# A change to a kernel

A Trainium2 kernel in raw Bass. Each change is traced through the code before it is run; then its result is given, and at the end why.

## The inputs

From the reference program:

~~~python
kernel_name = 'mk_adaln_d1_jaxref_r4_f8030c'
_drawn_inputs = setup_inputs
def setup_inputs(seed: int=0):
    np.random.seed(seed)
    _w = jnp.asarray
    def _L0_attn_setup():
        import jax, jax.numpy as jnp
        import numpy as np
        BATCH, SEQ, D_MODEL, D_STATE = (4, 1024, 512, 256)
        key = jax.random.key(seed)
        kx, kb, kc = jax.random.split(key, 3)
        x = jax.random.normal(kx, (BATCH, SEQ, D_MODEL), dtype=jnp.float32)
        B = jax.random.normal(kb, (D_STATE, D_MODEL), dtype=jnp.float32) * 0.01
        C = jax.random.normal(kc, (D_MODEL, D_STATE), dtype=jnp.float32) * 0.01
        D = jnp.zeros((D_MODEL,), dtype=jnp.float32)
        return {'x': x, 'B': B, 'C': C, 'D': D}
    _L0_attn_in = _L0_attn_setup()
    def _L0_ffn_setup():
        import jax, jax.numpy as jnp
        import numpy as np
        E = 8
        K = 2
        DIM = 512
        INTER = 352
        N_SHARED = 2
        STD = 0.02
        key = jax.random.key(seed)
        ks = jax.random.split(key, 9)
        B, S = (2, 512)
        return {'x': jax.random.normal(ks[0], (B, S, DIM), dtype=jnp.float32), 'gate_w': jax.random.normal(ks[1], (E, DIM), dtype=jnp.float32) * STD, 'router_bias': jnp.zeros((E,), dtype=jnp.float32), 'W1': jax.random.normal(ks[2], (E, DIM, INTER), dtype=jnp.float32) * STD, 'W3': jax.random.normal(ks[3], (E, DIM, INTER), dtype=jnp.float32) * STD, 'W2': jax.random.normal(ks[4], (E, INTER, DIM), dtype=jnp.float32) * STD, 'sw1': jax.random.normal(ks[5], (N_SHARED * INTER, DIM), dtype=jnp.float32) * STD, 'sw3': jax.random.normal(ks[6], (N_SHARED * INTER, DIM), dtype=jnp.float32) * STD, 'sw2': jax.random.normal(ks[7], (DIM, N_SHARED * INTER), dtype=jnp.float32) * STD}
    _L0_ffn_in = _L0_ffn_setup()
    _L0_c = _w((lambda *s: np.random.randn(*s).astype(np.float32) * 0.05)(1, 512))
    _L0_wmod = _w((lambda *s: np.random.randn(*s).astype(np.float32) * 0.05)(512, 6 * 512) * 512 ** (-0.5))
    _d = {'L0_attn_x': _L0_attn_in['x'], 'L0_attn_B': _L0_attn_in['B'], 'L0_attn_C': _L0_attn_in['C'], 'L0_attn_D': _L0_attn_in['D'], 'L0_ffn_gate_w': _L0_ffn_in['gate_w'], 'L0_ffn_router_bias': _L0_ffn_in['router_bias'], 'L0_ffn_W1': _L0_ffn_in['W1'], 'L0_ffn_W3': _L0_ffn_in['W3'], 'L0_ffn_W2': _L0_ffn_in['W2'], 'L0_ffn_sw1': _L0_ffn_in['sw1'], 'L0_ffn_sw3': _L0_ffn_in['sw3'], 'L0_ffn_sw2': _L0_ffn_in['sw2'], 'L0_c': _L0_c, 'L0_wmod': _L0_wmod}
    _x0 = _d['L0_attn_x']
    _d['L0_attn_x'] = jax.random.normal(jax.random.fold_in(jax.random.key(seed), 1), (1, 2048, 512), dtype=_x0.dtype)
    del _x0
    return _d
def setup_inputs(seed=0):
    import zlib
    import numpy as np
    out = dict(_drawn_inputs(seed))
    spreads = {'L0_attn_D': (0.0, 0.325), 'L0_ffn_router_bias': (0.0, 0.8)}
    factors = {'L0_attn_B': 6.532,
     'L0_attn_C': 6.521,
     'L0_ffn_gate_w': 8.0,
     'L0_ffn_W1': 7.96,
     'L0_ffn_W3': 7.806,
     'L0_ffn_W2': 7.794,
     'L0_ffn_sw1': 3.999,
     'L0_ffn_sw3': 3.911,
     'L0_ffn_sw2': 3.904}
    for name, (base, spread) in spreads.items():
        noise = np.random.default_rng([zlib.crc32(name.encode()), seed]).standard_normal(out[name].shape)
        drawn = base * np.exp(spread * noise) if base else spread * noise
        out[name] = jnp.asarray(drawn.astype(out[name].dtype))
    for name, factor in factors.items():
        out[name] = (out[name] * factor).astype(out[name].dtype)
    return out
~~~

## The kernel

This version passes the check below. Parts that the changes do not touch are left out, as marked.

~~~python
from contextlib import ExitStack
import concourse.bass as bass
from concourse import mybir
F32 = mybir.dt.float32
F32R = mybir.dt.float32r
BF16 = mybir.dt.bfloat16
I32 = mybir.dt.int32
U32 = mybir.dt.uint32
ALU = mybir.AluOpType
ACT = mybir.ActivationFunctionType
AX = mybir.AxisListType
P = 128
T, D, N, F, E = 2048, 512, 256, 352, 8
KD, KN = D // P, N // P
NT = T // P
NP = NT // 2
# ... lines 17 to 19 left out
WSZ = KD * UP + KF * D
WDN = KD * UP
PIECES = [(0, WDN // 2), (WDN // 2, WDN), (WDN, WSZ)]
NW = len(PIECES)
SMAX = 2 * T // P + E
SMIN = 2 * T // P
R = T + P
# ... lines 27 to 30 left out
CB = 2
NB = 2 * CB
# ... lines 33 to 45 left out
TB_FIN = TB_ORDER + E + 2
TB_ITERS = TB_FIN + E + 2
TB_JEND = TB_ITERS + 1
TB_PAR = TB_ITERS + 2
TBW = TB_PAR + E + 4
def build(nc, x, ccol, wmod, bt, ct, dvec, gwt, rb, w_all, consts, out):
# ... lines 52 to 57 stand in the diff
        def sem(name):
            return ctx.enter_context(nc.semaphore(name))
        bank = [ctx.enter_context(nc.psum_tensor(f"bank{i}", [P, 512], F32)) for i in range(8)]
        cst = sb("cst", [P, CW])
        def const(name):
            return cst[:, COL[name][0]:COL[name][1]]
# ... lines 64 to 66 left out
        x_all = sb("x_all", [P, NT, D])
# ... lines 68 to 70 left out
        mods = sb("mods", [P, 6, D])
        a12 = sb("a12", [P, 2, D])
        bhi = sb("bhi", [P, KD, N], F32R)
        blo = sb("blo", [P, KD, N], F32R)
        chi = sb("chi", [P, KN, D], F32R)
        clo = sb("clo", [P, KN, D], F32R)
# ... lines 77 to 84 left out
        zrow = sb("zrow", [P, D])
        tbuf = sb("tbuf", [P, 2, D])
        tmpa = sb("tmpa", [P, 2, D])
        h2 = sb("h2", [P, 2, D])
# ... lines 89 to 93 left out
        xtf = sb("xtf", [P, 2, D])
# ... lines 95 to 117 left out
        idxb = sb("idxb", [P, 2 * NB], U32)
# ... lines 119 to 136 left out
        xah, xal = sb("xah", [P, 2, D], F32R), sb("xal", [P, 2, D], F32R)
        xbh = thi[:, :, :].rearrange("p a b -> p (a b)").rearrange("p (b d) -> p b d", b=2)
        xbl = tlo[:, :, :].rearrange("p a b -> p (a b)").rearrange("p (b d) -> p b d", b=2)
        s1 = sb("s1", [P, F])
        sign5 = sb("sign5", [P, D])
# ... lines 142 to 145 left out
        xin = h2
        ybuf = tmpa
        hrow = [mods[:, 0:2, :], tmpa[:, :, :]]
        rowb = [raw[:, 2 * t * D:2 * t * D + 2 * D].rearrange("p (k d) -> p k d", k=2) for t in range(NB)]
# ... lines 150 to 153 left out
        ring = [x_all[:, r:r + KD, :] for r in (NT // 2, NT // 2 + KD, KD)]
# ... lines 155 to 161 left out
        l_w0 = [sem(f"l_w0{k}") for k in range(NW)]
# ... lines 163 to 188 left out
        s_stp = sem("s_stp")
        s_tanh = sem("s_tanh")
        s_shi = sem("s_shi")
        s_slo = sem("s_slo")
        s_xa, s_xb, s_xd = sem("s_xa"), sem("s_xb"), sem("s_xd")
        s_at = sem("s_at")
        s_x1 = sem("s_x1")
        s_u = sem("s_u")
# ... lines 197 to 202 stand in the diff
        s_rt = sem("s_rt")
        s_hrow = [sem("s_hrow"), sem("s_hrow_last")]
        s_w2g = sem("s_w2g")
        s_scat, s_scat2 = sem("s_scat"), sem("s_scat2")
        s_rank = sem("s_rank")
        s_row, s_tab = sem("s_row"), sem("s_tab")
        s_pad = sem("s_pad")
        w_hi, w_raw, w_ready = [sem(f"w_hi{k}") for k in range(NW)], sem("w_raw"), sem("w_ready")
        q = {}
        for sec in "ASC":
            for n in ("xt", "xhi", "xlo", "up", "silu", "g", "gt", "ghi", "glo", "dn", "y", "idx"):
                q[sec, n] = sem(f"{n}_{sec}")
            q[sec, "xin"] = [sem(f"xin{j}_{sec}") for j in range(2)]
            q[sec, "ydma"] = [sem(f"ydma{j}_{sec}") for j in range(2)]
# ... lines 217 to 219 left out
        s_brow = [sem(f"s_brow{t}") for t in range(NB)]
# ... lines 221 to 224 left out
        def iterations(eng, body, first=0):
            for it in range(first, 5):
                body(it, it, it)
            with eng.Fori(5, NP) as it:
# ... lines 229 to 232 left out
        def value(eng, v):
            if isinstance(v, int):
                return v
            at[0] += 1
            reg = eng.alloc_register(f"value{at[0]}")
            eng.reg_mov(reg, v)
            return reg
        def of_slot_a(w, w_a, k):
            a, b = PIECES[k]
            if k < NW - 1:
                h = KD // (NW - 1)
                return w_a[:, h * k:h * k + h, E:UPA], raw[:, a:b].rearrange("p (k c) -> p k c", c=UP)
            return w[:, SH + a:SH + b], raw[:, a:b]
        def pairs_of_b(eng):
            return eng.value_load(ti[0:1, TB_ITERS:TB_ITERS + 1], min_val=NP - 2, max_val=SMAX // 2 - 2) + 2
        def h2_bank(lo, j):
            return bank[(6, 4)[j]] if lo > NP else bank[4 + j]
        def live(lag, lo, hi):
# ... lines 251 to 256 stand in the diff
                    step(i, j, None, "B")
            iters = known()
# ... lines 259 to 267 stand in the diff
                    step(iters + c, j, c, "C")
            if not unrolled:
                with eng.Fori(first, NP - 1) as c:
                    for j in range(2):
                        step(iters + c, j, c, "C")
            for j in range(2):
                step(iters + (NP - 1), j, NP - 1, "C")
            return iters
        @block.sync
        def _(sp):
# ... lines 278 to 294 left out
            sp.dma_start(dbc, dvec.to_broadcast([P, D])).then_inc(l_attn, 16)
# ... lines 296 to 309 left out
            sp.dma_start(ys[SMIN * P:, :].rearrange("(s p) d -> p s d", p=P),
                         zrow[:, :].unsqueeze(1).to_broadcast([P, SMAX - SMIN, D])).then_inc(s_pad, 16)
            sp.dma_start(xs[E * R:, :], zrow[:, :]).then_inc(s_pad, 16)
            sp.dma_start(xs[0:E * R, :].rearrange("(e r) d -> r e d", r=R)[0:P],
                         zrow[:, :].unsqueeze(1).to_broadcast([P, E, D])).then_inc(s_pad, 16)
            sp.wait_ge(s_mod, 6)
            for g in range(2, 4):
                tiles(g)
            def load(src, j, row):
                sp.dma_start(xin[:, j, :], src[bass.ds(row, P), :]).then_inc(q["S", "xin"][j], 16)
# ... lines 320 to 331 stand in the diff
                    rows_of_pair(NP - 1, 0)
                elif routes(lo, hi):
                    p = it - 4
                    left = value(sp, p * 64)
                    sp.wait_ge(s_nat, p * 16 + 16)
# ... lines 337 to 342 stand in the diff
                    sp.dma_start(hs[bass.ds(p * 2 * P, 2 * P), :].rearrange("(b p) d -> p b d", p=P),
                                 h2[:, :, :]).then_inc(s_nat, 16)
            sp.wait_ge(s_a12, 3)
            sp.wait_ge(s_colT, 1)
# ... lines 347 to 357 stand in the diff
                sp.wait_ge(q["S", "y"], s * 2 + (j + 1))
                sp.dma_start(ys[bass.ds(s * (2 * P) + j * P, P), :], ybuf[:, j, :]).then_inc(q["S", "ydma"][j], 16)
            def store_out(c, j):
                sp.wait_ge(s_c4, (c - CB) * 2 + (j + 1))
                sp.dma_start(out[bass.ds(c * (2 * P) + j * P, P), :], ybuf[:, j, :]).then_inc(q["C", "ydma"][j], 16)
            def store_first(t):
# ... lines 364 to 378 stand in the diff
            next_b(0, 0)
            next_b(0, 1)
            store_y(0, 0)
            with sp.Fori(1, iters - 2) as s:
                for j in range(2):
                    next_b(s, j)
# ... lines 385 to 401 stand in the diff
                        store_first(m // 2)
            for c in (NP - 2, NP - 1):
                for j in range(2):
                    store_out(c, j)
            for j in range(2):
                sp.wait_ge(q["C", "ydma"][j], 16 * (NP - CB))
            sp.wait_ge(s_bout, 16 * NB)
        @block.gpsimd
        def _(pool):
# ... lines 411 to 415 left out
            def fetch_raw(row):
                pool.dma_start(raw[:, :], w_all[bass.ds(row * P, P), :], max_dma_last_dim=2176).then_inc(w_raw, 16)
            def fetch(row, off, pieces=range(NW)):
                for k in pieces:
                    a, b = PIECES[k]
                    pool.dma_start(whi[:, bass.ds(off + (SH + a), b - a)], w_all[bass.ds(row * P, P), a:b],
                                   max_dma_last_dim=8192).then_inc(w_hi[k], 16)
            def load(n, row, off, used):
                fetch_raw(row)
                pool.wait_ge(q["S", "up"], used)
                fetch(row, off, (0, 1))
                pool.wait_ge(s_bidx, 1)
                low(n, off, (0, 1))
                pool.wait_ge(q["S", "dn"], used)
                fetch(row, off, (2,))
                low(n, off, (2,))
# ... lines 432 to 435 left out
            def low(n, off, pieces=range(NW)):
                raw_there, hi_there = value(pool, n * 16), value(pool, n * 16)
                for k in pieces:
# ... lines 439 to 443 left out
                    pool.tensor_tensor(wlo[:, bass.ds(off + (SH + a), b - a)], raw[:, a:b],
                                       whi[:, bass.ds(off + (SH + a), b - a)].bitcast(F32),
# ... lines 446 to 451 left out
            def with_d(p):
# ... lines 453 to 456 left out
                xp = x_all[:, bass.ds(p * 2, 2), :]
# ... lines 458 to 472 left out
            def body(it, lo, hi):
                if lo == 2:
                    times_d(1)
                if live(2, lo, hi):
# ... lines 477 to 483 left out
                if live(0, lo, hi):
# ... lines 485 to 488 left out
                if lo > 2 and live(0, lo, hi):
                    times_d(it)
                    with_d(it)
                if lo == hi == 3:
                    pool.wait_ge(w_ready, NW)
                    fetch_raw(SHARED_B)
                    fetch(SHARED_B, WSZ)
                if lo in (NP, NP + 1):
                    pool.wait_ge(s_h2, (lo - 2) * 2 + 2)
                    low(1, WSZ, [[0, 1], [2]][lo - NP])
# ... lines 499 to 505 stand in the diff
                    if isinstance(p, int) and p == NP - 1:
                        landed = 16 * (NP - 1)
                    pool.wait_ge(s_fold, 1)
                    pool.wait_ge(s_hrow[last], landed)
                    pool.wait_ge(s_rt, known)
                    for j in range(2):
                        for k in range(2):
                            pool.indirect_dma_start(
                                xs[:, :], bass.IndirectOffsetOnAxis(ap=idx4[last][:, 2 * j + k:2 * j + k + 1], axis=0),
                                hrow[last][:, j, :], None).then_inc(s_scat2 if last else s_scat, 16)
                if lo == NP + 2:
                    hi_part(0, lambda: pool.wait_ge(q["A", "up"], NT))
# ... lines 518 to 550 left out
            pool.wait_ge(l_w0[NW - 1], 16)
            down_a = raw[:, WDN:WSZ].rearrange("p (m d) -> p m d", d=D)
            pool.tensor_tensor(down_a, down_a, mods[:, 5, :].unsqueeze(1).to_broadcast([P, KF, D]),
# ... lines 554 to 557 left out
            def table(at, low_, high_):
                return pool.value_load(ti[0:1, bass.ds(at, 1)], min_val=low_, max_val=high_)
            def table(at, low_, high_):
                return pool.value_load(ti[0:1, bass.ds(at, 1)], min_val=low_, max_val=high_)
# ... lines 562 to 564 left out
            pool.wait_ge(w_ready, 3 * NW)
            load(3, table(TB_ORDER + 1, 0, E), WSZ, NB)
            with pool.Fori(3, jend) as n:
                row = table(n + (TB_ORDER - 1), 0, E)
                fin = table(n + (TB_FIN - 2), NB, SMAX + NB)
                off = table(n + (TB_PAR + 1), 0, WSZ)
                pool.wait_ge(w_ready, (n + 1) * NW)
                load(n + 1, row, off, fin)
            iters = pairs_of_b(pool)
            stored, split = value(pool, iters * 16), value(pool, (jend + 1) * NW)
# ... lines 575 to 578 left out
            def gather(c, j):
                m = (c - CB) * 2 + j
                known, used = value(pool, m * 2 + 2), value(pool, m - 1)
                pool.wait_ge(s_tab, 1)
                pool.wait_ge(q["C", "idx"], known)
                if not (isinstance(c, int) and c == CB):
                    pool.wait_ge(s_c2, used)
                for k, dst in ((0, tbuf), (1, xtf)):
                    pool.indirect_dma_start(dst[:, j, :], None, ys[:, :],
                                            bass.IndirectOffsetOnAxis(ap=idx[j][k][:, :], axis=0)
                                            ).then_inc(s_gath[j], 16)
            def gather_first(t, k):
                pool.wait_ge(s_bidx, 1)
                pool.indirect_dma_start(rowb[t][:, k, :], None, ys[:, :],
                                        bass.IndirectOffsetOnAxis(ap=idxb[:, 2 * t + k:2 * t + k + 1], axis=0)
                                        ).then_inc(s_brow[t], 16)
            for j in range(2):
                gather(CB, j)
            for c in range(CB + 1, NP):
                for j in range(2):
                    gather(c, j)
                    n = (c - CB - 1) * 2 + j
                    if n == 0:
                        gather_first(0, 0)
                    if n + 1 < 2 * NB:
                        gather_first((n + 1) // 2, (n + 1) % 2)
# ... lines 605 to 616 stand in the diff
                n = p * 2 + (j + 1)
                act.wait_ge(q["A", "up"], n)
                if lo > 3 or j:
                    act.wait_ge(q["A", "g"], p * 2 + j)
                act.activation(s1[:, :], bank[2][:, E:E + F], ACT.Silu).then_inc(q["A", "silu"], 1)
                act.activation(lg[:, bass.ds(p * 2 + j, 1), :].rearrange("p a e -> p (a e)"), bank[2][:, 0:E],
                               ACT.Copy).then_inc(s_lg, 1)
# ... lines 624 to 630 stand in the diff
                    act.wait_ge(q["A", "dn"], p * 2 + j)
                act.activation(gth[:, :], bank[4 + j][:, 0:FP], ACT.Copy).then_inc(q["A", "ghi"], 1)
            def scores(p):
                act.wait_ge(s_lg, p * 2 + 2)
                act.activation(sc[:, bass.ds(p * 2, 2), :], lg[:, bass.ds(p * 2, 2), :],
                               ACT.Sigmoid).then_inc(s_sc, 1)
            def first_weights(k):
                a, b = PIECES[k]
                act.wait_ge(l_w0[k], 16)
                if k == NW - 1:
                    act.wait_ge(s_w2g, 1)
                act.activation(*of_slot_a(whi, whi_a, k), ACT.Copy).then_inc(s_w0, 1)
            def turned(p, lo):
                act.wait_ge(s_tT, p + 1)
                if lo > 1:
                    act.wait_ge(s_stp, p)
# ... lines 647 to 650 left out
            def normalise(it):
# ... lines 652 to 654 left out
                for j in range(2):
                    xt = x_all[:, bass.ds(it * 2 + j, 1), :].rearrange("p a d -> p (a d)")
                    act.activation(tbuf[:, j, :], xt, ACT.Identity, bias=nm1[:, j:j + 1],
                                   scale=rs1[:, j:j + 1]).then_inc(s_t, 1)
            def states(p, lo):
                act.wait_ge(s_stp, p + 1)
# ... lines 661 to 671 left out
            def body(it, lo, hi):
                if live(1, lo, hi):
                    turned(it - 1, lo)
                if live(3, lo, hi):
# ... lines 676 to 683 left out
                if live(1, lo, hi):
                    states(it - 1, lo)
                if live(0, lo, hi):
                    normalise(it)
                if live(3, lo, hi):
# ... lines 689 to 721 left out
            def result(i, j):
                act.wait_ge(q["S", "dn"], i * 2 + (j + 1))
                if isinstance(i, int) and i == CB:
                    act.wait_ge(s_scat, 64 * (NP - 1))
                    act.wait_ge(s_scat2, 64)
                else:
                    act.wait_ge(q["S", "ydma"][j], (i - CB) * 16)
# ... lines 729 to 749 stand in the diff
                else:
                    act.wait_ge(q["S", "dn"], i * 2 + j)
                act.activation(gth[:, :], bank[4][:, 0:FP], ACT.Copy).then_inc(q["S", "ghi"], 1)
                if (sec == "S" and not (isinstance(i, int) and i + j == CB)) or (sec == "C" and isinstance(c, int) and c + j == CB):
                    result(i - 1 + j, 1 - j)
# ... lines 755 to 757 left out
            steps(act, step, known)
        @block.tensor
        def _(pe):
            def product(dst, pairs):
                n = len(pairs)
                for m, (ah, al, bh, bl) in enumerate(pairs):
                    pe.matmul(dst, ah, bh, start=(m == 0), stop=False)
                    pe.matmul(dst, ah, bl, start=False, stop=False)
                    mm = pe.matmul(dst, al, bh, start=False, stop=(m == n - 1))
# ... lines 767 to 783 left out
                    for k in range(KD):
                        mm = pe.matmul(bank[5][:, n:n + 1], btr[:, k, n * P:(n + 1) * P],
                                       cols[:, 0, k:k + 1], start=(k == 0), stop=(k == KD - 1))
                mm.then_inc(s_bsaT, 1)
            def transposes(dst, src):
# ... lines 789 to 797 stand in the diff
                        pe.wait_ge(w_ready, there[m // (KD // 2)])
                    for h in range(2):
                        if sec == "A":
                            w, n = m * UPA + h * (E + F), F + (1 - h) * E
                        else:
                            w, n = off + (SH + m * UP + h * F), F
                        wh, wl = whi[:, bass.ds(w, n)], wlo[:, bass.ds(w, n)]
                        dst = bank[2 + h][:, 0:n]
                        pe.matmul(dst, xh[:, j, a], wh, start=(m == 0), stop=False)
                        pe.matmul(dst, xh[:, j, a], wl, start=False, stop=False)
                        mm = pe.matmul(dst, xl[:, j, a], wh, start=False, stop=(m == KD - 1))
                mm.then_inc(q[sec, "up"], 1)
            def down(sec, i, j, off, to, there=None):
                pe.wait_ge(q[sec, "glo"], i * 2 + (j + 1))
                if there:
                    pe.wait_ge(w_ready, there)
                for m in range(KF):
                    a = slice(m * P, (m + 1) * P)
                    w = off + (SH + WDN + m * D)
                    wh, wl = whi[:, bass.ds(w, D)], wlo[:, bass.ds(w, D)]
                    dst = bank[to + j][:, :]
                    pe.matmul(dst, gth[:, a], wh, start=(m == 0), stop=False)
                    pe.matmul(dst, gth[:, a], wl, start=False, stop=False)
                    mm = pe.matmul(dst, gtl[:, a], wh, start=False, stop=(m == KF - 1))
                mm.then_inc(q[sec, "dn"], 1)
            def turn_g(dst):
                for m in range(KF):
# ... lines 825 to 831 stand in the diff
                if lo > 1:
                    pe.wait_ge(s_tlo, p * 2)
                if lo > 3:
                    pe.wait_ge(q["A", "g"], (p - 3) * 2 + 2)
                    pe.wait_ge(s_lg, (p - 3) * 2 + 2)
# ... lines 837 to 839 left out
            def states(p, lo):
# ... lines 841 to 848 left out
                mm.then_inc(s_stp, 1)
# ... lines 850 to 872 left out
            def body(it, lo, hi):
                if live(1, lo, hi):
                    turn_t(it - 1, lo)
                if live(3, lo, hi) and lo < NP + 2:
                    p = it - 3
                    pe.wait_ge(s_h2, p * 2 + 2)
                    if lo > NP:
                        pe.wait_ge(s_tanh, NP * 2)
                        pe.wait_ge(q["A", "xlo"], p * 2 - 1)
                        pe.wait_ge(q["A", "glo"], p * 2 - 1)
                    elif lo > 3:
# ... lines 884 to 889 left out
                    mm.then_inc(s_h2T, 1)
                if live(2, lo, hi):
                    attention(it - 2, lo)
                if live(3, lo, hi):
                    if lo == hi == 3:
                        pe.wait_ge(w_ready, NW - 1)
                        pe.wait_ge(s_gwl, 1)
                    if live(1, lo, hi):
# ... lines 898 to 901 left out
                    up("A", it - 3, 0, 0)
                if live(2, lo, hi):
                    pe.wait_ge(s_x1, (it - 2) * 2 + 2)
                if live(4, lo, hi):
                    last_tile(it - 4, lo)
                if live(3, lo, hi):
                    pe.wait_ge(q["A", "xlo" if lo > NP else "xhi"], (it - 3) * 2 + 2)
                    pe.wait_ge(q["A", "g"], (it - 3) * 2 + 1)
                    turn_g(bank[4]).then_inc(q["A", "gt"], 1)
                if live(1, lo, hi):
                    states(it - 1, lo)
                if live(3, lo, hi):
                    pe.wait_ge(s_lg, (it - 3) * 2 + 1)
                    up("A", it - 3, 1, 0)
                if lo == NP + 1:
                    pe.wait_ge(s_h2, NT)
                    pe.wait_ge(q["A", "xlo"], NT - 2)
                    pe.wait_ge(q["A", "glo"], NT - 3)
                    for j in range(2):
                        mm = transposes(h2_bank(lo, j), h2[:, j, :])
# ... lines 922 to 928 stand in the diff
                        pe.wait_ge(q["A", "y"], (it - 4) * 2 + 1)
                    if lo == hi == 3:
                        pe.wait_ge(w_ready, NW)
                    down("A", p, 0, 0, 0)
                    pe.wait_ge(q["A", "g"], p * 2 + 2)
# ... lines 934 to 962 left out
            need_up = [pe.alloc_register(f"need_up{k}") for k in range(2)]
            need_dn = [pe.alloc_register(f"need_dn{j}") for j in range(2)]
            def look_up(n, j):
                pe.reg_mov(off_b[j], pe.value_load(ti[0:1, bass.ds(n + TB_OFF, 1)], min_val=0, max_val=WSZ))
                need = pe.value_load(ti[0:1, bass.ds(n + TB_NEED, 1)], min_val=2 * NW, max_val=NW * (E + 2))
                for k in range(2):
                    pe.reg_mov(need_up[k], need + (k + 1))
# ... lines 970 to 1001 stand in the diff
                        if CB * 2 >= i * 2 + j - 2 > 0:
                            pe.wait_ge(s_by, i * 2 + j - 2)
                        elif i * 2 + j - 2 > 0:
                            pe.wait_ge(q["S", "y"], i * 2 + j - 2 - NB)
                    elif c is None or isinstance(c, int) and (c - CB) * 2 + j <= 2:
                        pe.wait_ge(q["S", "y"], i * 2 + (j - 2 - NB))
                    else:
                        pe.wait_ge(q["C", "y"], c * 2 + (j - 2 - NB))
                    down("S", i - 1 + j, 1 - j, before, 5, 2 * NW if before is WSZ else need_dn[1 - j])
                if sec == "B" and i + j == CB:
                    pe.wait_ge(s_tab, 1)
                    look_up(0, 0)
                elif sec == "S":
                    look_up(i * 2 + (j + 1 - NB), 1 - j)
                elif sec == "C" and isinstance(c, int) and c + j == CB:
                    pe.reg_mov(off_b[1], off_b[0])
                    pe.reg_mov(need_dn[1], need_dn[0])
                if first:
# ... lines 1020 to 1022 left out
            iters = steps(pe, step, lambda: pairs_of_b(pe))
            pe.wait_ge(q["C", "y"], NT - 2 - NB)
            down("S", iters + (NP - 1), 1, pe.snap(off_b[1], min_val=0, max_val=WSZ), 5)
        @block.vector
        def _(dve):
# ... lines 1028 to 1055 left out
                dve.tensor_tensor(gbuf[:, 0:F], s1[:, :], bank[3][:, 0:F], ALU.mult).then_inc(q["A", "g"], 1)
# ... lines 1057 to 1060 left out
            def finish_a(p, j, lo):
                dve.wait_ge(q["A", "dn"], p * 2 + (j + 1))
                xt = x_all[:, bass.ds(p * 2 + j, 1), :].rearrange("p a d -> p (a d)")
                dve.tensor_tensor(xt, bank[j][:, :], xt, ALU.add).then_inc(q["A", "y"], 1)
            def route(p, lo, *which):
                pair = bass.ds(p * 2, 2)
                others = sel[:, :, :].unsqueeze(2).to_broadcast([P, 2, E, E])
                own = sel[:, :, :].unsqueeze(3).to_broadcast([P, 2, E, E])
                for n in which:
# ... lines 1070 to 1100 left out
                    if n == 11:
                        last = isinstance(p, int) and p == NP - 2
                        if isinstance(p, int) and p == NP - 1:
                            dve.wait_ge(s_scat, (NP - 2) * 64)
                        elif lo > 4 and not last:
                            dve.wait_ge(s_scat, p * 64)
                        rows_of_pair = idx4[last][:, :].rearrange("p (t k) -> p t k", k=2)
# ... lines 1108 to 1151 left out
            def table_rest():
                link(dve.tensor_scalar(tqi[:, :], tq[:, :], 0.0, None, ALU.add), False)
                link(dve.tensor_scalar(ti[:, TB_NEED:TB_NEED + S], tq[:, 0:S], float(NW), 2.0 * NW,
                                       ALU.mult, ALU.add), False)
                link(dve.tensor_scalar(ti[:, TB_NEED + S:TB_NEED + S + 1], last_n, float(NW), 2.0 * NW,
# ... lines 1157 to 1169 left out
                dve.tensor_scalar(ti[:, TB_FIN:TB_FIN + J], tr[:, 1 + J:1 + 2 * J], float(NB), None,
# ... lines 1171 to 1175 left out
            def turned_low(p, lo):
                dve.wait_ge(s_thi, p * 2 + 2)
                if lo > 1:
                    dve.wait_ge(s_stp, p)
# ... lines 1180 to 1183 left out
            def normalise(it, lo, after=lambda j: None):
# ... lines 1185 to 1188 left out
                for j in range(2):
                    xt = x_all[:, bass.ds(it * 2 + j, 1), :].rearrange("p a d -> p (a d)")
                    dve.tensor_scalar(tbuf[:, j, :], xt, mv1[:, j, 0:1], rs1[:, j:j + 1],
                                      ALU.subtract, ALU.mult).then_inc(s_t, 1)
                    after(j)
            def states_low(p):
                dve.wait_ge(s_shi, p + 1)
# ... lines 1196 to 1202 stand in the diff
                for j in range(2):
                    dve.wait_ge(q["A", "xhi"], p * 2 + (j + 1))
                    dve.tensor_tensor(xal[:, j, :], h2_bank(lo, j)[:, :], xah[:, j, :].bitcast(F32),
                                      ALU.subtract).then_inc(q["A", "xlo"], 1)
            def first_stats(it, lo):
                if lo < 4:
                    dve.wait_ge([l_x[0], l_x23, l_x[1], l_x[1]][lo], 16)
                for j in range(2):
                    xt = x_all[:, bass.ds(it * 2 + j, 1), :].rearrange("p a d -> p (a d)")
                    dve.bn_stats(bn1[:, j, :], xt).then_inc(s_bn1, 1)
# ... lines 1213 to 1220 left out
            def body(it, lo, hi):
# ... lines 1222 to 1224 left out
                if live(1, lo, hi) and lo > 1:
                    turned_low(it - 1, lo)
                if live(3, lo, hi) and lo < NP + 2:
# ... lines 1228 to 1231 left out
                if live(2, lo, hi):
# ... lines 1233 to 1235 left out
                    for j in range(2):
                        xt = x_all[:, bass.ds(p * 2 + j, 1), :].rearrange("p a d -> p (a d)")
                        dve.tensor_tensor(xt, bank[j][:, :], xt, ALU.add).then_inc(s_x1, 1)
                if live(0, lo, hi) and lo != 2:
                    first_stats(it, lo)
                if live(2, lo, hi):
# ... lines 1242 to 1245 left out
                    for j in range(2):
                        xt = x_all[:, bass.ds(p * 2 + j, 1), :].rearrange("p a d -> p (a d)")
                        dve.bn_stats(bn2[:, j, :], xt).then_inc(s_bn2, 1)
                if live(0, lo, hi):
# ... lines 1250 to 1253 left out
                if live(2, lo, hi):
# ... lines 1255 to 1260 left out
                if live(3, lo, hi):
# ... lines 1262 to 1265 left out
                if live(2, lo, hi):
                    p = it - 2
                    dve.wait_ge(s_st2, p * 2 + 2)
                    if lo > 2:
                        dve.wait_ge(s_h2T, p)
                        dve.wait_ge(s_nat, p * 16)
                    else:
                        dve.wait_ge(s_modc, 3)
                    for j in range(2):
                        xt = x_all[:, bass.ds(p * 2 + j, 1), :].rearrange("p a d -> p (a d)")
                        dve.scalar_tensor_tensor(h2[:, j, :], xt, mv2[:, j, 0:1], mods[:, 4, :],
# ... lines 1277 to 1280 left out
                if live(4, lo, hi):
                    finish_a(it - 4, 1, lo)
                between(4)
                if live(2, lo, hi):
# ... lines 1285 to 1296 left out
                if live(3, lo, hi):
                    low_a(it - 3, 0, lo)
                if lo == 0:
                    normalise(it, lo)
                if live(1, lo, hi):
                    states_low(it - 1)
                if live(3, lo, hi):
                    product_a(it - 3, 1, lo)
# ... lines 1305 to 1311 stand in the diff
                if live(3, lo, hi):
                    low_a(it - 3, 1, lo)
                if lo < NP + 2:
                    between(*range(KM + 1, KR))
            body(0, 0, 0)
# ... lines 1317 to 1358 left out
            with dve.Fori(5, NP) as it:
# ... lines 1360 to 1362 left out
            def routed():
# ... lines 1364 to 1382 left out
                dve.tensor_copy(idxb[:, :].rearrange("p (t k) -> p t k", k=2),
                                pos[:, 0:NB, :]).then_inc(s_bidx, 1)
            def offsets(c, j):
                if not (isinstance(c, int) and c == CB):
                    dve.wait_ge(s_gath[j], (c - CB) * 32)
                for k in range(2):
                    dve.tensor_copy(idx[j][k][:, :], pos[:, bass.ds(c * 2 + j, 1), k]).then_inc(q["C", "idx"], 1)
# ... lines 1390 to 1407 left out
            def finish(i, c, j, iters):
                dve.wait_ge(q["S", "dn"], i * 2 + (j + 1))
                xt = x_all[:, c * 2 + j, :]
                y, n = ybuf[:, j, :], (c - CB) * 2 + (j + 1)
                dve.wait_ge(s_gath[j], (c - CB) * 32 + 32)
                if c == CB:
                    dve.wait_ge(q["S", "ydma"][j], iters * 16)
                else:
                    dve.wait_ge(q["C", "ydma"][j], (c - CB) * 16)
                w = [wts[:, c * 2 + j:c * 2 + j + 1, k] for k in range(2)]
                dve.scalar_tensor_tensor(y, tbuf[:, j, :], w[0], bank[5 + j][:, :],
                                         ALU.mult, ALU.add).then_inc(q["C", "y"], 1)
                dve.wait_ge(q["C", "y"], n)
                dve.scalar_tensor_tensor(y, xtf[:, j, :], w[1], y, ALU.mult, ALU.add).then_inc(s_c2, 1)
                dve.wait_ge(s_c2, n)
                dve.tensor_tensor(y, y, mods[:, 5, :], ALU.mult).then_inc(s_c3, 1)
                dve.wait_ge(s_c3, n)
                dve.tensor_tensor(y, y, xt, ALU.add).then_inc(s_c4, 1)
# ... lines 1426 to 1438 stand in the diff
                s0 = sec == "S" and isinstance(i, int) and i + j == CB
                if s0:
                    routed()
                dve.wait_ge(q["S", "silu"], i * 2 + (j + 1))
                dve.wait_ge(q["S", "up"], i * 2 + (j + 1))
                if first:
                    dve.wait_ge(q["A", "gt"], NT)
                else:
                    dve.wait_ge(q["S", "gt"], i * 2 + j)
                if first:
                    route(NP - 1, NP + 3, *range(KM + 1, KR))
                dve.tensor_tensor(gbuf[:, 0:F], s1[:, :], bank[3][:, 0:F], ALU.mult).then_inc(q["S", "g"], 1)
# ... lines 1451 to 1458 stand in the diff
                    finish_a(NP - 1, 1, NP + 3)
                dve.wait_ge(q["S", "ghi"], i * 2 + (j + 1))
                if first:
                    dve.wait_ge(q["A", "dn"], NT)
                else:
# ... lines 1464 to 1466 left out
                if sec == "B" and not first or s0:
                    finish_b(i * 2 + j - 1)
                if sec == "S" and isinstance(i, int) and i == CB + 1:
                    offsets(CB, j)
                if sec == "C" and c + j > CB:
                    finish(i - 1 + j, c - 1 + j, 1 - j, held[0])
                    if not last:
# ... lines 1474 to 1478 left out
            iters = steps(dve, step, known, True)
            finish(iters + (NP - 1), NP - 1, 1, iters)
def kernel(L0_attn_x, L0_attn_B, L0_attn_C, L0_attn_D, L0_ffn_gate_w, L0_ffn_router_bias, L0_ffn_W1,
# ... lines 1482 to 1489 left out
    def pack(n, w1, w3, w2):
        packed[n, :, :WDN] = np.concatenate([chunks(w1), chunks(w3)], axis=2).reshape(P, WDN)
        w2p = np.zeros((FP, D), f)
        w2p[:F] = w2
        packed[n, :, WDN:] = chunks(w2p).reshape(P, KF * D)
# ... lines 1495 to 1498 left out
    for n, h in ((SHARED_A, slice(0, F)), (SHARED_B, slice(F, 2 * F))):
        pack(n, s1[h].T, s3[h].T, s2[:, h].T)
# ... lines 1501 to 1515 left out
    arrays = {
        "x": np.asarray(L0_attn_x)[0],
        "ccol": np.asarray(L0_c).reshape(KD, P).T,
        "wmod": np.asarray(L0_wmod),
        "bt": chunks(np.asarray(L0_attn_B).T),
        "ct": chunks(np.asarray(L0_attn_C).T),
        "dvec": np.asarray(L0_attn_D)[None, :],
        "gwt": chunks(np.asarray(L0_ffn_gate_w).T),
# ... lines 1524 to 1529 left out
    args = [nc.dram_tensor(k, a.shape, mybir.dt.from_np(a.dtype), kind="ExternalInput").ap()
            for k, a in arrays.items()]
    res = nc.dram_tensor("out", (T, D), F32, kind="ExternalOutput").ap()
    build(nc, *args, res)
    r = run_bass_kernel_spmd(nc, [arrays], core_ids=[0])
    return r.results[0]["out"].reshape(1, T, D)
~~~

## The check

Each version is built for the chip and then run in the instruction-level simulator with its race detector on. The run must end, and the outputs must be finite and agree with the reference within bounds. A version can fail by a data race, a semaphore race, a deadlock, NaN or inf, wrong values, a read of memory that it has not written, or a refusal by the build. The simulator fills memory that was never written with NaN and refuses most reads of bytes that still belong to an earlier tile. The race detector takes semaphore waits and drains, with what follows from them, as order. Queue order serves between TensorE's matmuls and transposes, except in the row-tile case below; on another engine it does not order a compute instruction's write after an earlier compute instruction's read, whatever the distance. It also counts as data races, when nothing orders them, two engines on one PSUM bank and 32-partition quadrant, reads included; two matmuls from different row tiles of one tiling mode into one bank and quadrant; and two Pool instructions in which different Q7 cores both read or both write the same 16 partitions, the cores being counted from each operand's start partition. A wait on an engine's compute instruction covers its earlier compute instructions. Most reads of SBUF or PSUM bytes last written under another tensor's name are refused, padding included.

## Change 1, to the kernel above

~~~diff
--- before.py
+++ after.py
@@ -52,6 +52,8 @@
     hs = nc.dram_tensor("hs_rows", (T, D), F32, kind="Internal").ap()
     xs = nc.dram_tensor("xs_rows", (E * R + P, D), F32, kind="Internal").ap()
     ys = nc.dram_tensor("ys_rows", (SMAX * P, D), F32, kind="Internal").ap()
+    xth = nc.dram_tensor("xt_high", (T, D), F32, kind="Internal").ap()
+    xtl = nc.dram_tensor("xt_low", (T, D), F32, kind="Internal").ap()
     with ExitStack() as ctx:
         def sb(name, shape, dt=F32):
             return ctx.enter_context(nc.sbuf_tensor(name, shape, dt))
@@ -197,6 +199,7 @@
         s_h2 = sem("s_h2")
         s_nat = sem("s_nat")
         s_h2T = sem("s_h2T")
+        s_xts = sem("s_xts")
         s_lg = sem("s_lg")
         s_gwh, s_gwl = sem("s_gwh"), sem("s_gwl")
         s_sc = sem("s_sc")
@@ -251,6 +254,10 @@
             return lo - lag >= 0 and hi - lag < NP
         def routes(lo, hi):
             return lo - 4 >= 0 and hi - 4 < NP
+        def routed_next(i, j, c, sec):
+            if sec == "B":
+                return i * 2 + j == NB - 1
+            return sec == "S" and not (c == -1 and j == 1)
         def steps(eng, step, known, unrolled=False):
             for i in range(CB):
                 for j in range(2):
@@ -259,9 +266,11 @@
             for i in range(CB, CB + 2):
                 for j in range(2):
                     step(i, j, None, "S")
-            with eng.Fori(CB + 2, iters + CB) as i:
+            with eng.Fori(CB + 2, iters + (CB - 1)) as i:
                 for j in range(2):
                     step(i, j, None, "S")
+            for j in range(2):
+                step(iters + (CB - 1), j, -1, "S")
             first = NP - 1 if unrolled else CB + 2
             for c in range(CB, first):
                 for j in range(2):
@@ -320,12 +329,20 @@
             def rows_of_pair(p, b):
                 sp.dma_start(hrow[b], hs[bass.ds(p * 2 * P, 2 * P), :].rearrange("(b p) d -> p b d", p=P)
                              ).then_inc(s_hrow[b], 16)
+            def load_x(t, j):
+                for dst, src in ((xbh, xth), (xbl, xtl)):
+                    sp.dma_start(dst[:, j, :].bitcast(F32), src[t * P:(t + 1) * P, :]).then_inc(q["C", "xin"][j], 16)
+            def store_x(p):
+                sp.wait_ge(q["A", "xlo"], p * 2 + 2)
+                for dst, src in ((xth, xah), (xtl, xal)):
+                    sp.dma_start(dst[bass.ds(p * 2 * P, 2 * P), :].rearrange("(b p) d -> p b d", p=P),
+                                 src[:, :, :].bitcast(F32)).then_inc(s_xts, 16)
             def body(it, lo, hi):
                 if lo == NP + 2:
-                    sp.wait_ge(s_nat, NP * 16)
-                    sp.wait_ge(s_h2T, NP)
+                    sp.wait_ge(s_stp, NP)
+                    sp.wait_ge(s_xts, 32 * (NP - 1))
                     for t in range(2):
-                        load(hs, t, t * P)
+                        load_x(t, t)
                     sp.wait_ge(s_xd, NP)
                     rows_of_pair(NP - 2, 1)
                     sp.wait_ge(s_scat, 64 * (NP - 2))
@@ -337,6 +354,8 @@
                     if lo > 4:
                         sp.wait_ge(s_scat, left)
                     rows_of_pair(p, 0)
+                if live(3, lo, hi):
+                    store_x(it - 3)
                 if live(2, lo, hi):
                     p = it - 2
                     sp.wait_ge(s_h2, p * 2 + 2)
@@ -347,11 +366,12 @@
             iterations(sp, body)
             def next_b(s, j):
                 row = row_of(s * 2 + (j + 3))
-                sp.wait_ge(q["S", "xt"], s * 2 + (j + 2 + NB))
+                sp.wait_ge(q["S", "xt"], s * 2 + (j + 2))
                 load(xs, 1 - j, row)
-            def next_c(s, j, tile):
-                sp.wait_ge(q["S", "xt"], s * 2 + (j + 2 + NB))
-                load(hs, 1 - j, tile * P)
+            def next_c(k):
+                if k < NT - NB:
+                    sp.wait_ge(q["S", "up"], iters * 2 + (NB + k - 1))
+                    load_x(NB + k, k % 2)
             def row_of(n):
                 return sp.value_load(ti[0:1, bass.ds(n + TB_ROW, 1)], min_val=0, max_val=E * R)
             def store_y(s, j):
@@ -364,15 +384,18 @@
                 sp.wait_ge(s_b4, t + 1)
                 sp.dma_start(out[t * P:(t + 1) * P, :], rowb[t][:, 1, :]).then_inc(s_bout, 16)
             for t in range(2, NB):
-                sp.wait_ge(q["S", "xt"], t - 1)
-                load(hs, t % 2, t * P)
+                sp.wait_ge(q["S", "up"], t - 1)
+                load_x(t, t % 2)
+            sp.wait_ge(s_nat, NP * 16)
+            sp.wait_ge(s_h2T, NP)
             sp.wait_ge(s_pad, 48)
             sp.wait_ge(s_scat, 64 * (NP - 1))
             sp.wait_ge(s_scat2, 64)
             sp.wait_ge(s_row, 1)
             for n in range(3):
                 row = row_of(n)
-                sp.wait_ge(q["S", "xt"], NB - 1 + n)
+                if n > 1:
+                    sp.wait_ge(q["S", "xt"], n - 1)
                 load(xs, n % 2, row)
             sp.wait_ge(s_tab, 1)
             iters = pairs_of_b(sp)
@@ -385,17 +408,17 @@
                     store_y(s - 1 + j, 1 - j)
             next_b(iters - 2, 0)
             store_y(iters - 3, 1)
-            for n in range(-3, 0):
-                j = n % 2
-                next_c(iters + (n - j) // 2, j, NB + n + 3)
-                store_y(iters + (n - j) // 2 - 1 + j, 1 - j)
+            store_y(iters - 2, 0)
+            for j in range(2):
+                next_c(j)
+                store_y(iters + (j - 2), 1 - j)
             for c in range(CB, NP):
                 for j in range(2):
-                    if 2 * c + j + 3 < NT:
-                        next_c(iters + (c - CB), j, 2 * c + j + 3)
-                    if c + j == CB:
+                    k = (c - CB) * 2 + j
+                    next_c(k + 2)
+                    if k == 0:
                         store_y(iters - 1, 1)
-                    elif 2 * c + j + 3 < NT:
+                    elif k < NT - NB - 3:
                         store_out(c - 1 + j, 1 - j)
                     m = (c - CB) * 2 + j - 4
                     if 0 <= m < 2 * NB and m % 2 == 1:
@@ -499,7 +522,7 @@
                 if lo == NP + 2:
                     pool.wait_ge(w_ready, 2 * NW)
                     for t in range(2):
-                        pool.wait_ge(q["S", "xin"][t], 16)
+                        pool.wait_ge(q["C", "xin"][t], 32)
                     fetch_raw(0)
                 def scatter(p, last):
                     landed, known = 16 if last else value(pool, p * 16 + 16), value(pool, p * KR + KR)
@@ -605,12 +628,13 @@
         @block.scalar
         def _(act):
             def high(i, j, src):
-                act.wait_ge(q["S", "xt"], i * 2 + (j + 1))
+                act.wait_ge(q["S", "xt"], (i - CB) * 2 + (j + 1))
                 act.activation(xbh[:, j, :], src[:, :], ACT.Copy).then_inc(q["S", "xhi"], 1)
             def high_a(p, lo):
                 act.wait_ge(s_h2T, p + 1)
                 if lo > 3:
                     act.wait_ge(q["A", "up"], p * 2)
+                    act.wait_ge(s_xts, p * 32)
                 for j in range(2):
                     act.activation(xah[:, j, :], h2_bank(lo, j)[:, :], ACT.Copy).then_inc(q["A", "xhi"], 1)
             def hidden(p, j, lo):
@@ -624,7 +648,6 @@
                 if lo == NP + 1 and j == 1:
                     high_a(NP - 1, lo)
                 if lo == NP + 2 and j == 1:
-                    high(0, 0, bank[6])
                     scores(NP - 1)
                 act.wait_ge(q["A", "gt"], n)
                 if lo > 3 or j:
@@ -729,21 +752,15 @@
                 act.activation(ybuf[:, j, :], bank[5 + j][:, :], ACT.Copy).then_inc(q["S", "y"], 1)
             def step(i, j, c, sec):
                 first, last = sec == "B" and i + j == 0, sec == "C" and isinstance(c, int) and c * 2 + j == NT - 1
-                early = sec == "B" and i == 0
-                def next_high():
-                    if not first:
-                        act.wait_ge(q["S", "up"], i * 2 + j)
+                if routed_next(i, j, c, sec):
+                    act.wait_ge(q["S", "up"], i * 2 + j)
                     high(i + j, 1 - j, bank[j])
-                if not last and not early:
-                    next_high()
                 act.wait_ge(q["S", "up"], i * 2 + (j + 1))
                 if first:
                     act.wait_ge(q["A", "g"], NT)
                 else:
                     act.wait_ge(q["S", "g"], i * 2 + j)
                 act.activation(s1[:, :], bank[2][:, 0:F], ACT.Silu).then_inc(q["S", "silu"], 1)
-                if early:
-                    next_high()
                 act.wait_ge(q["S", "gt"], i * 2 + (j + 1))
                 if first:
                     act.wait_ge(q["A", "dn"], NT)
@@ -789,9 +806,14 @@
                 for k in range(KD):
                     mm = pe.transpose(dst[:, k * P:(k + 1) * P], src[:, k * P:(k + 1) * P], ident)
                 return mm
-            def up(sec, i, j, off, there=None):
+            def up(sec, i, j, off, there=None, loaded=None):
                 xh, xl = (xah, xal) if sec == "A" else (xbh, xbl)
-                pe.wait_ge(q[sec, "xlo"], i * 2 + (j + 1))
+                if loaded is not None:
+                    pe.wait_ge(q["C", "xin"][j], loaded * 32)
+                elif sec == "A":
+                    pe.wait_ge(q["A", "xlo"], i * 2 + (j + 1))
+                else:
+                    pe.wait_ge(q["S", "xlo"], (i - CB) * 2 + (j + 1))
                 for m in range(KD):
                     a = slice(m * P, (m + 1) * P)
                     if there and m % (KD // 2) == 0:
@@ -825,7 +847,7 @@
                     mm = pe.transpose(dst[:, m * P:(m + 1) * P], gbuf[:, m * P:(m + 1) * P], ident)
                 return mm
             def turn(i, j, dst):
-                pe.wait_ge(q["S", "xin"][j], i * 16 + 16)
+                pe.wait_ge(q["S", "xin"][j], (i - CB) * 16 + 16)
                 transposes(dst, xin[:, j, :]).then_inc(q["S", "xt"], 1)
             def turn_t(p, lo):
                 pe.wait_ge(s_t, p * 2 + 2)
@@ -922,7 +944,6 @@
                     mm.then_inc(s_h2T, 1)
                 if lo == NP + 2:
                     ranks(it - 4)
-                    turn(0, 0, bank[6])
                 if live(3, lo, hi):
                     p = it - 3
                     if lo > 3:
@@ -970,32 +991,25 @@
                 pe.reg_mov(need_dn[j], need + NW)
             def step(i, j, c, sec):
                 first, last = sec == "B" and i + j == 0, sec == "C" and isinstance(c, int) and c * 2 + j == NT - 1
-                early = sec == "B" and i == 0
                 off, before = WSZ, WSZ
                 if sec != "B":
                     off = pe.snap(off_b[j], min_val=0, max_val=WSZ)
                     if not (isinstance(i, int) and i + j == CB):
                         before = pe.snap(off_b[1 - j], min_val=0, max_val=WSZ)
-                def next_turn():
-                    if first:
-                        pe.wait_ge(q["A", "y"], NT - 1)
-                    else:
-                        pe.wait_ge(q["A", "y"], NT)
-                        pe.wait_ge(q["S", "xlo"], i * 2 + j)
+                if routed_next(i, j, c, sec):
+                    pe.wait_ge(q["A", "y"], NT)
+                    if sec == "S" and not (isinstance(i, int) and i + j == CB):
+                        pe.wait_ge(q["S", "xlo"], (i - CB) * 2 + j)
                     turn(i + j, 1 - j, bank[j])
-                if not last and not early:
-                    next_turn()
                 if first:
                     pe.wait_ge(q["A", "g"], NT)
                     pe.wait_ge(s_lg, NT)
                 else:
                     pe.wait_ge(q["S", "g"], i * 2 + j)
-                up("S", i, j, off, [NW + 1, NW + 2] if sec == "B" else need_up)
+                up("S", i, j, off, [NW + 1, NW + 2] if sec == "B" else need_up,
+                   i + 1 if sec == "B" else c + 1 if sec == "C" else None)
                 if first:
                     ranks(NP - 1)
-                if early:
-                    next_turn()
-                if first:
                     last_tile(NP - 1, NP + 3)
                 else:
                     if isinstance(i, int):
@@ -1196,7 +1210,7 @@
                 dve.tensor_tensor(slo[:, :, :], st[:, :, :], shi[:, :, :].bitcast(F32),
                                   ALU.subtract).then_inc(s_slo, 1)
             def lows(i, j, src):
-                dve.wait_ge(q["S", "xhi"], i * 2 + (j + 1))
+                dve.wait_ge(q["S", "xhi"], (i - CB) * 2 + (j + 1))
                 dve.tensor_tensor(xbl[:, j, :], src[:, :], xbh[:, j, :].bitcast(F32),
                                   ALU.subtract).then_inc(q["S", "xlo"], 1)
             def lows_a(p, lo):
@@ -1305,7 +1319,6 @@
                 if lo == NP + 1:
                     lows_a(NP - 1, lo)
                 if lo == NP + 2:
-                    lows(0, 0, bank[6])
                     between(*range(KM + 1, KR))
                 if live(3, lo, hi):
                     finish_a(it - 3, 0, lo)
@@ -1426,13 +1439,9 @@
             held = []
             def step(i, j, c, sec):
                 first, last = sec == "B" and i + j == 0, sec == "C" and c * 2 + j == NT - 1
-                early = sec == "B" and i == 0
-                def next_lows():
-                    if not first:
-                        dve.wait_ge(q["S", "up"], i * 2 + j)
+                if routed_next(i, j, c, sec):
+                    dve.wait_ge(q["S", "up"], i * 2 + j)
                     lows(i + j, 1 - j, bank[j])
-                if not last and not early:
-                    next_lows()
                 if sec == "B" and i * 2 + j == 1:
                     dve.wait_ge(q["A", "y"], NT)
                     table_rows()
@@ -1451,8 +1460,6 @@
                 m = (c - CB) * 2 + j - 3 if sec == "C" else -1
                 if 0 <= m < 2 * NB:
                     finish_first(m // 2, m % 2)
-                if early:
-                    next_lows()
                 if sec == "B" and i * 2 + j == 1:
                     table_rest()
                 if first:
~~~

### Trace

1. The hunks in order (NP=8, NT=16, CB=2, NB=4, I=`iters`≥8):
- New DRAM tensors `xth`, `xtl` [2048,512] and new semaphore `s_xts`.
- `routed_next` added; `steps` peels the last S pair with c=-1.
- SP: `load_x` (xth/xtl to xbh/xbl, on `q["C","xin"]`) and `store_x` (xah/xal to xth/xtl, on `s_xts`); the lo=10 waits change; `store_x(it-3)` is added.
- SP: `next_b` drops NB, `next_c` is rewritten, and the B loads, routed loads and tail stores change.
- Pool waits `q["C","xin"][t]` 32.
- ACT: `high` is rebased by CB, `high_a` waits `s_xts`, the bank[6] `high` and `early` go.
- PE: `up` gains `loaded`, `turn` is rebased, the bank[6] turn and `next_turn` go.
- DVE: `lows` is rebased, the bank[6] `lows` and `next_lows` go.

2. Does `store_x` collide with the writers of xah/xal? `store_x(p)` waits `q["A","xlo"] >= p*2+2`, which follows both `lows_a` writes. Each of those waited `xhi`, so xah is complete too. The next writer, `high_a(p+1)`, waits `s_xts >= (p+1)*32`: 32 for p+1=1, 128 for 4, 224 for 7. DVE rewrites xal only behind `xhi`, hence behind that same wait. Reads and rewrites are ordered for pairs 0 to 6.

3. Can a wrong increment meet an `s_xts` wait? `store_x(p)` cannot issue before xlo reaches 2p+2, which is after ACT passed `s_xts >= p*32`. SP's wait for 224 precedes `store_x(7)` in its own stream. Each threshold is the full count of what is in flight.

4. Is there a cycle through the new ACT wait? `high_a(p)` needs `store_x(p-1)`, in SP trip p+2, behind `s_scat >= (p-2)*64`, which is the scatters up to pair p-3. At lo=9, `high_a(7)` needs `store_x(6)`, behind `s_scat` 320 (pairs 0 to 4). The calls that place `route` and `scatter` in their trips are left out. The printed lines show no cycle.

5. The first loads, at lo=10. xbh/xbl are views of thi/tlo, so the name is unchanged. `sp.wait_ge(s_stp, NP)` covers the last `states` matmul; its operands are left out. `s_xts >= 224` covers rows 0 to 255, which `load_x(0,0)` and `load_x(1,1)` read. The dropped waits `s_nat` 128 and `s_h2T` 8 guarded h2. They reappear before the xs loads, the first remaining DMA writers of `xin`.

6. Are the operands legal? Both sides of each new DMA are F32 after `.bitcast(F32)`. The Trainium skill ("DMA: Bandwidth & Descriptors") ties only casting DMAs to GpSimd, so SP may issue these. On a float32r matmul operand last written through an F32 view, the Trainium skill does not say, and that point stays open.

7. Section B. Tile t uses slot t%2. `up` waits `loaded*32`: 32 for i=0, 64 for i=1. `load_x(2,0)` waits `up >= 1` (tile 0 finished with slot 0) and `load_x(3,1)` waits `up >= 2`. At step (1,1), `high(2,0,bank[1])` waits `up >= 3`, the last reader of slot 0, and `xt >= 1`. PE's turn into bank[1] waits `q["A","y"] >= 16`, which covers `finish_a`. The first `up` lost its `xlo` wait but keeps `q["A","g"] >= NT` and `s_lg >= NT` for banks 2 and 3.

8. The routed counts. Turns happen at B(1,1) and at every S step except (c=-1, j=1), so 1+(2I-1)=2I.
- Loads: n=0 and n=1 have no `xt` wait, n=2 waits `xt >= 1`, and `next_b(0,0)` loads row 3 into slot 1 behind `xt >= 2`. `next_b(I-2,0)` loads row 2I-1, the last.
- `turn(2,0)` waits 16 and `turn(3,0)` waits 32.
- `up` at (2,0) waits xlo 1, and at (I+1,1) waits 2I.
- The turn at (2,1) into bank[1] waits xlo 1, the read of its previous content.
- With c=-1, PE's test `(c - CB) * 2 + j <= 2` gives -6 or -5 and takes the S branch.
All of these counts agree.

9. Section C slots. `next_c(0)` waits `up >= 2I+3`, the last routed tile in slot 0. `next_c(1)` waits 2I+4, and `next_c(11)` waits 2I+14 (tile 13, slot 1). PE waits `(c+1)*32`: 96 at c=2, the third load of the slot, and 256 at c=7. The condition `k < 9` equals the old `2c+j+3 < 16`. It stores tiles 4 to 11, and the tail stores 12 to 15.

10. Can the SP order deadlock? `result(I+1,0)` needs `store_y(I-2,0)`, issued before `next_c(0)`. `result(I+1,1)` needs `store_y(I-2,1)`, issued right after it. `next_c(2)` waits `up` 2I+5, which needs load 4, the previous `g` and the weights (`w_ready`). `store_y(I-1,1)` follows and frees the gathers. Every wait has its producer earlier.

11. Who orders the last `store_x` against its readers?
- In SP trip lo=10, `live(3,10,10)` holds, so `store_x(7)` issues after the `if lo == NP + 2` block. It writes rows 1792 to 2047 of xth and xtl and takes `s_xts` from 224 to 256.
- `s_xts` is new, so all its waits stand in the diff: `sp.wait_ge(s_xts, 32 * (NP - 1))` is 224, and `act.wait_ge(s_xts, p * 32)` reaches 224 at most, at p=7. Nothing waits for 256.
- `next_c(10)` and `next_c(11)` call `load_x(14,0)` and `load_x(15,1)`, which read rows 1792 to 1919 and 1920 to 2047. Their only wait is `q["S","up"]`.
- Do later SP DMAs that are waited on (`xin`, `ydma`) cover it? The same skill page states that completion is not FIFO per issuing engine, and that a DMA reading what an earlier DMA wrote must wait on that DMA's semaphore, even on the same queue.
- The check's rule that a wait covers an engine's earlier instructions would close this only if it extended to DMA completions, which that page denies for the chip.
The write by `store_x(7)` and the reads of tiles 14 and 15 have no ordering edge, on any schedule.

12. The remaining place. Pool's wait for 32 on `q["C","xin"][t]` matches the two 16-increments of the first load. It delays `fetch_raw(0)` and what stands behind it on Pool, and guards none of the loaded bytes.

13. Weighing. Counts, slots and banks close in steps 2, 3 and 7 to 10, while steps 4 and 5 rest partly on lines left out. The float32r view of step 6 could bring a refusal at build, which would come first, but no printed line or page establishes it. The missing wait for `s_xts` 256 is visible in the diff and independent of timing. By then the store has probably long landed, so the values would look right. The forecast is that the race detector reports a data race on xth/xtl between `store_x(7)` and `load_x(14,0)`.

Verdict before the run: it fails with a data race (chance of passing: 13 in 100).

### Result

The version failed with a data race.

~~~text
RaceCondition: Single-core race (core 0)
READ(hs_rows) without proper synchronization with prior op WRITE(hs_rows) that updates s_nat to 128, but this READ only waited on s_nat >= 112. Both are SDMA packets (numbered per (queue, engine) ring, over the whole run, in the order their producers registered them): prior is packets on HWDGE queue of SP (qSPDynamicHW) engines 0,1,2,3,4,5,6,7,8,9,10,11,12,13,14,15 (#51 on engine 0); current is packets on HWDGE queue of SP (qSPDynamicHW) engines 0,1,2,3,4,5,6,7,8,9,10,11,12,13,14,15 (#57 on engine 0): same ring (engine 0), but no packet from #51 up to (not including) #57 carries DMB, and a bit [cut]
Prior Instruction I-169 :  SP DMACopy wait:S[s_h2]>=16 out=[dt.float32@hs_rows_set+917504:[[512, 128], [65536, 2], [1, 512]]] in=[dt.float32@h2_set:[[1024, 128], [512, 2], [1, 512]]] queue=qSPDynamicHW mode=Copy oob_is_err=True cce_op=AluOpType.bypass single_packet=False ant_dge_precooked=True  update:S[s_nat]+=16
Current Instruction I-179 :  SP DMACopy wait:S[s_scat]>=384 out=[dt.float32@mods_set:[[3072, 128], [512, 2], [1, 512]]] in=[dt.float32@hs_rows_set+917504:[[512, 128], [65536, 2], [1, 512]]] queue=qSPDynamicHW mode=Copy oob_is_err=True cce_op=AluOpType.bypass single_packet=False ant_dge_precooked=True  update:S[s_hrow]+=16
~~~

## Trying a fix

The message, cut at its end, names I-169, the trip-9 store of h2 into `hs` that raises `s_nat` to 128, and I-179, `rows_of_pair(NP - 1, 0)`. Both start at element 917504 = 1792*512, pair 7. I-179 waits for `s_scat` 384; its knowledge of `s_nat` 112 comes likely through DVE's wait before the last h2, behind `s_h2` 16. The change removed `sp.wait_ge(s_nat, NP * 16)` from the `lo == NP + 2` block; step 5 saw only its h2 role. A repair can wait for 128 before that read. Placed after the `load_x` loop, it leaves those loads free and also serves the later h2 overwrites. The same slip, found in step 11, lets tiles 14 and 15 load without `s_xts` 256; the later `s_nat` line becomes that wait.

~~~diff
--- before.py
+++ after.py
@@ -345,4 +345,5 @@
                         load_x(t, t)
                     sp.wait_ge(s_xd, NP)
+                    sp.wait_ge(s_nat, NP * 16)
                     rows_of_pair(NP - 2, 1)
                     sp.wait_ge(s_scat, 64 * (NP - 2))
@@ -387,5 +388,5 @@
                 sp.wait_ge(q["S", "up"], t - 1)
                 load_x(t, t % 2)
-            sp.wait_ge(s_nat, NP * 16)
+            sp.wait_ge(s_xts, NP * 32)
             sp.wait_ge(s_h2T, NP)
             sp.wait_ge(s_pad, 48)
~~~

SP issues the last `hs` store in trip 9 and `store_x(7)` in trip 10, so both waits, 128 and 256, have their producers earlier in the same stream and are full counts. They order the pair 7 read and the loads of tiles 14 and 15. Neither adds a cycle. The remaining risk is a fault hidden behind the first one, in left-out lines such as the readers of thi or the float32r view; the printed counts agree. Chance of passing: 77 in 100.

The patched version passed the check.

The run confirms that the patch satisfies the check; the patched version was not run on a chip. The first edit cures the fault, and the new source of the first loads stays. `rows_of_pair(NP - 2, 1)` now also awaits pair 7's store, whose rows it does not read. The try calls the missing wait for `s_xts` 256 "the same slip", but that order likely exists already, as told below.

## Why change 1 failed

The Trainium skill ("DMA: Bandwidth & Descriptors") gives the rule: a DMA that reads what an earlier DMA wrote must wait for its completion, even on the same queue. Before the change, the wait at the head of SP's `if lo == NP + 2` block protected this read; the new `s_xts` wait cannot, because `store_x(6)` is issued before the last `hs` store. A chip could scatter stale rows of pair 7 into `xs` (not run).

The trace in hindsight. The race was forecast for a wrong cause. Step 5 says the dropped waits "guarded h2"; `s_nat` 128 also guarded `hs` rows 1792 to 2047 for `rows_of_pair(NP - 1, 0)`.

Step 11 says "no ordering edge, on any schedule", and step 13 rests on it; the message names another race and, naming one pair only, does not decide this one. The DMA page says a completion increment lands only after earlier writes from that SDMA engine, so the later 128-partition `load_x(2, 0)`, awaited by PE at 64 before `up` increments, likely orders `store_x(7)` before the loads of tiles 14 and 15. The patched version waits for 256 all the same.

The build accepted step 6's float32r view. Step 6 says that only casting DMAs are tied to GpSimd; the DMA page ties accumulation during a DMA to it as well, and the new DMAs do neither. Steps 4 and 5 rested on left-out lines.

To carry over. When a wait on a DMA's completion semaphore is moved later, list what it ordered between the old and the new position, on its own engine or on one that waits for that engine: reads and rewrites of the bytes that the DMA wrote, and rewrites of the bytes that it read. Each read, each rewrite of bytes that the DMA wrote, and each rewrite of bytes that it read, unless by a plain DMA of the same queue on the same SDMA engines, needs another ordered path to the completion of every DMA whose bytes it touches.
